# A change to a kernel

A Trainium2 kernel in raw Bass. Each change is traced through the code before it is run; then its result is given, and at the end why.

## The inputs

From the reference program:

~~~python
kernel_name = 'mk_flamingo_gated_d2_seqx_r4_1c288c'
~~~

The reference program's inputs, by name, type and shape:

~~~text
x: float32 [2, 512, 256]
ctx_768: float32 [2, 1024, 192]
mask_BxS2_bk0: bool [2, 1024]
g_xattn: float32 [2]
g_ffn: float32 [2]
L0_xattn_ln_x_g: float32 [192]
L0_xattn_ln_x_b: float32 [192]
L0_xattn_ln_l_g: float32 [256]
L0_xattn_ln_l_b: float32 [256]
L0_xattn_qn_g: float32 [64]
L0_xattn_kn_g: float32 [64]
L0_xattn_Wq: float32 [256, 256]
L0_xattn_Wkv: float32 [512, 192]
L0_xattn_Wlkv: float32 [512, 256]
L0_xattn_Wo: float32 [256, 256]
L0_xattn_bo: float32 [256]
L0_ffn_k0: bool [512, 1024]
L0_ffn_k1: bool [1024, 1024]
L0_ffn_k2: bool [1024, 256]
L0_ffn_s0: float32 []
L0_ffn_s1: float32 []
L0_ffn_s2: float32 []
L1_xattn_Wq: float32 [256, 1024]
L1_xattn_Wk: float32 [192, 1024]
L1_xattn_Wv: float32 [192, 1024]
L1_xattn_Wo: float32 [1024, 256]
L1_xattn_bo: float32 [256]
L1_ffn_gate_w: float32 [16, 256]
L1_ffn_gate_bias: float32 [16]
L1_ffn_w1: float32 [16, 192, 256]
L1_ffn_w2: float32 [16, 256, 192]
L1_ffn_w3: float32 [16, 192, 256]
L1_ffn_ws1: float32 [192, 256]
L1_ffn_ws2: float32 [256, 192]
L1_ffn_ws3: float32 [192, 256]
~~~

## The kernel

This version passes the check below. Parts that the changes do not touch are left out, as marked.

~~~python
from contextlib import ExitStack
import concourse.bass as bass
from concourse import mybir
from concourse.alu_op_type import AluOpType as ALU
F32 = mybir.dt.float32
F32R = mybir.dt.float32r
U8 = mybir.dt.uint8
U32 = mybir.dt.uint32
ACT = mybir.ActivationFunctionType
AX = mybir.AxisListType
P = 128
NB, S, D = 2, 512, 256
KT = D // P
TT = S // P
NCTX, DC = 1024, 192
DC1 = DC - P
CT = NCTX // P
DH = 64
NK0 = NCTX + S
NK1 = NCTX
HG = 4
NG1 = 1024 // DH // HG
UNITS = 16
BLOCKS = UNITS // 2
FF = 1024
MT = FF // P
E, EI = 16, 192
ET = 26
LN_EPS = 1e-5
SCALE = DH ** -0.5
# ... lines 31 to 37 stand in the diff
LN_BANKS = [(0, 1), (6, 7)]
W0 = {"q": 0, "lkv": 512, "kv": 1536, "wo": 2560}
W0_COLS = 3072
W1 = {"q": 0, "k": 512, "v": 1024, "wo": 1536}
W1_COLS = 2048
WE_COLS = 768
CHUNK = 1024
R_LN, R_W, R_XC = 0, 4096, 10240
R_AT = 2048
R_ATT0 = 14336
R_ATT1 = 18432
R_COLS = 40960
CONST = ["ln_x_g0", "ln_x_g1", "ln_x_b0", "ln_x_b1", "ln_l_g0", "ln_l_g1", "ln_l_b0", "ln_l_b1",
         "qn", "kn", "s0", "s1", "s2", "gx0", "gx1", "gf0", "gf1"]
NC_ = len(CONST)
def build(nc, x_d, ctx_d, ctxT_d, mask_d, cst_d, bo_d, gbias_d, w0_d, k0_d, k1_d, k2_d, w1_d, gw_d, we_d,
          eye_d, ones_d, iota_d, out_d, comb_d):
    with ExitStack() as stack:
        program(nc, stack, x_d, ctx_d, ctxT_d, mask_d, cst_d, bo_d, gbias_d, w0_d, k0_d, k1_d, k2_d, w1_d,
                gw_d, we_d, eye_d, ones_d, iota_d, out_d, comb_d)
def program(nc, stack, x_d, ctx_d, ctxT_d, mask_d, cst_d, bo_d, gbias_d, w0_d, k0_d, k1_d, k2_d, w1_d,
# ... lines 59 to 67 left out
    half_ones = sb("half_ones", [P, 2])
    tg = sb("tg", [P, 8])
    bo = sb("bo", [P, D])
    st6 = sb("st6", [P, 8, 6])
    mv = sb("mv", [P, 8, 2])
    rstd = sb("rstd", [P, 16])
    nmax = sb("nmax", [P, 8])
    sums = sb("sums", [P, 32])
    rr = sb("rr", [P, 128])
    FA = sb("FA", [P, 4096])
    FB = sb("FB", [P, 2816])
    wst = sb("wst", [P, 2048])
    xs = sb("xs", [P, 512])
    mvc = sb("mvc", [P, 8, 2])
    LNH0 = R[:, R_LN:R_LN + 1024].rearrange("p (k n) -> p k n", k=KT)
    LNL0 = R[:, R_LN + 1024:R_LN + 2048].rearrange("p (k n) -> p k n", k=KT)
    LNH = R[:, R_LN:R_LN + 2048].rearrange("p (k n) -> p k n", k=KT)
    LNL = R[:, R_LN + 2048:R_LN + 4096].rearrange("p (k n) -> p k n", k=KT)
# ... lines 86 to 91 stand in the diff
    late0 = [FA[:, 2048 + D * t:2048 + D * (t + 1)] for t in range(TT)]
    late1 = [FA[:, 2048:2304], FA[:, 2304:2560], FA[:, 3584:3840], FA[:, 3840:4096]]
    early = [wst[:, 1536:1792], wst[:, 1792:2048], xs[:, 0:256], xs[:, 256:512]]
    latent_aff = [[FA[:, 2560:3072], FA[:, 3072:3584]], [FA[:, 3584:4096], FA[:, 1024:1536]]]
    ctx_v = [buf[:, 0:CT * DC].rearrange("p (t n) -> p t n", t=CT) for buf in (FA, wst)]
    ctx_aff = [[FB[:, 1792 + 512 * kt:2304 + 512 * kt] for kt in range(2)],
               [FA[:, 1536 + 512 * kt:2048 + 512 * kt] for kt in range(2)]]
    PS = stack.enter_context(nc.psum_tensor("PS", [P, 8, 512], F32))
    class Attention:
        def __init__(self, layer):
            self.layer = layer
            nk = NK0 if layer == 0 else NK1
            self.nk, self.kt, self.ng, self.nb = nk, nk // P, nk // 512, nk // 512
            at = R_ATT0 if layer == 0 else R_ATT1
            def take(cols):
                nonlocal at
                at += cols
                return R[:, at - cols:at]
            self.q = take(HG * 512).rearrange("p (j n) -> p j n", j=HG)
            self.k = take(HG * nk).rearrange("p (j n) -> p j n", j=HG)
            self.q_lo = (take(1024) if layer == 1 else R[:, R_AT:R_AT + 1024]).rearrange("p (j n) -> p j n", j=2)
            self.v = take(self.kt * 512).rearrange("p (t h c) -> p t h c", h=HG, c=P)
            self.pt = [take(2 * self.kt * 256).rearrange("p (r t n) -> p r t n", r=2, t=self.kt) for _ in range(2)]
            if layer == 1:
# ... lines 116 to 119 left out
            self.probs = FA[:, 0:2 * nk].rearrange("p (r n) -> p r n", r=2)
            self.tmp = FA[:, 3072:3584].rearrange("p (r n) -> p r n", r=2)
            self.wo = (W0 if layer == 0 else W1)["wo"]
            self.score = [PS[:, 3 * r:3 * r + self.nb, :].rearrange("p b n -> p (b n)") for r in range(2)]
        def turn(self, u, g_):
            if g_ == 0:
                return PS[:, 6, :]
            return PS[:, 2, :] if self.layer == 1 else PS[:, 3 * (u % 2) + g_, :]
    L0, L1 = Attention(0), Attention(1)
    halves = [(slice(0, DH), slice(DH, P)), (slice(DH, P), slice(0, DH))]
    def key_block(i):
        return (i, slice(0, 512)) if i < 2 else ((i - 2) // 3, slice((i - 2) % 3 * 512, (i - 2) % 3 * 512 + 512))
    def key_low(eng, i, h):
        (rows, other), (p, cols) = halves[h], key_block(i)
        lo = L0.q_lo[rows, p, cols] if i < 2 else L0.k[other, 2 * p + h, cols]
        hi = (L0.q if i < 2 else L0.k)[rows, 2 * p + h, cols]
        return eng.tensor_tensor(lo, FA[rows, 512 * i:512 * i + 512], hi.bitcast(F32), ALU.subtract)
# ... lines 137 to 143 left out
    fw2 = R[:, 9216:9728].rearrange("p (r n) -> p r n", r=2)
    hf = FA[:, 0:1024].rearrange("p (r n) -> p r n", r=2)
    k0b = FA[:, 2560:3584].bitcast(U8).rearrange("p (k n) -> p k n", k=4)
    k12b = FB[:, 2048:2688].bitcast(U8).rearrange("p (r n) -> p r n", r=2)
    ew = [[R[:, R_W + 1536 * r + 768 * j:R_W + 1536 * r + 768 * (j + 1)] for j in range(2)] for r in range(2)]
    eh = R[:, 18432:20480].rearrange("p (r j n) -> p r j n", r=2, j=2)
    gw = [R[:, 9856 + 32 * j:9888 + 32 * j].rearrange("p (k n) -> p k n", k=KT) for j in range(2)]
    est = wst[:, 0:1536].rearrange("p (r n) -> p r n", r=2)
    silu = FA[:, 0:1024].rearrange("p (r n) -> p r n", r=2)
    hcomb = FA[:, 1024:2048].rearrange("p (r n) -> p r n", r=2)
    hful = FA[:, 2560:3584].rearrange("p (r n) -> p r n", r=2)
    comb = FB[:, 0:2048].rearrange("p (r n) -> p r n", r=2)
    gst = wst[:, 1536:1568]
    RT = FB[:, 2048:2816]
    comb_rows = [xs[0:E, :], FA[0:E, 3584:4096]]
    names = (
        "x_in0 x_in1 ctx_in mask_in cst_in bo_in w0_in0 w0_in1 w1_in k0_in k1_in0 k1_in1 ctxT_in0 ctxT_in1 gw_in we_in0 we_in1 comb_in0 comb_in1 "
        "comb_out stores zeroed gates bo_gated bo_added w0_split maskbias_ready "
# ... lines 162 to 168 stand in the diff
    s = {n: sem(n) for n in names}
    def first(eng, name, value):
        if not isinstance(value, int) or value > 0:
            eng.wait_ge(s[name], value)
    class Steps:
        def __init__(self, eng, name):
            self.eng, self.sem, self.base, self.n = eng, s[name], 0, 0
        def __call__(self, ins):
            self.n += 1
            ins.then_inc(self.sem, 1)
        def wait(self):
            self.eng.wait_ge(self.sem, self.base + self.n)
    mm = nc.tensor.matmul
    eye_ap = eye[:, :]
    def three(pairs):
        out = []
        for (ah, al), (bh, bl) in pairs:
            out += [(ah, bh), (al, bh), (ah, bl)]
        return out
    def group(out, passes, skip=False):
        for n, (a, b) in enumerate(passes):
            last = mm(out, a, b, start=(n == 0), stop=(n == len(passes) - 1), skip_group_check=skip)
        return last
    def wcol(layer, name, kt, width, a, b):
        off = (W0 if layer == 0 else W1)[name] + kt * width
        return off + a, off + b
    def wpair(layer, name, kt, width, a, b, rows=P):
        lo, hi = wcol(layer, name, kt, width, a, b)
        return WH[0:rows, lo:hi], WL[0:rows, lo:hi]
    def context_passes(layer, name, width, a, b, xc, c, z, weights_first):
        w0, w1 = wpair(layer, name, 0, width, a, b), wpair(layer, name, 1, width, a, b)
# ... lines 200 to 205 left out
    def _(sp):
        sp.sem_inc(s["f3_done"], AHEAD_F3)
        sp.sem_inc(s["e_y"], AHEAD_Y)
        sp.sem_inc(s["g_done"], AHEAD_G)
# ... lines 210 to 248 left out
        for c in range(2):
            sp.wait_ge(s["xc_lo"], c + 1)
# ... lines 251 to 254 left out
        sp.wait_ge(s["w1o_split"], 1)
        sp.dma_start(wst[:, 0:W1_COLS], w1_d[1]).then_inc(s["w1_in"], 16)
        with sp.Fori(0, NG1 - 2) as g:
            sp.wait_ge(s["w1o_split"], g + 2)
            sp.dma_start(wst[:, 0:W1_COLS], w1_d[bass.ds(g + 2, 1)].rearrange("g p n -> (g p) n")).then_inc(s["w1_in"], 16)
        sp.wait_ge(s["w1o_split"], NG1)
# ... lines 261 to 277 left out
        for r in range(2):
            sp.wait_ge(s["e_full"], 2 * r + 2)
            comb_load(2 * r, r, f"comb_in{r}")
        with sp.Fori(1, ET // 2 - 1) as i:
            for r in range(2):
                sp.wait_ge(s["e_split_out"], 2 * i + r + 1)
                sp.dma_start(est[:, r, :], we_d[bass.ds(2 * i + 2 + r, 1)].rearrange("g p n -> (g p) n")
                             ).then_inc(s[f"we_in{r}"], 16)
                sp.wait_ge(s["e_full"], 4 * i + 2 * r + 2)
                comb_load(4 * i + 2 * r, r, f"comb_in{r}")
        for t in range(NB * TT):
            sp.wait_ge(s["out_ready"], t + 1)
            sp.dma_start(out_d[t // TT, (t % TT) * P:(t % TT) * P + P, :], x[:, t, :]).then_inc(s["stores"], 16)
        sp.wait_ge(s["stores"], 16 * NB * TT)
    @block.gpsimd
    def _(pool):
        step = Steps(pool, "pool_step")
        g = nc.gpsimd
        def split(hi, lo, src):
# ... lines 297 to 302 stand in the diff
            name = "qk0_hi" if L.layer == 0 else "pj_hi"
            pool.wait_ge(s[name], count)
            for slot in range(HG):
                rows, other = halves[slot % 2]
                pool.sem_inc(s["pool_free"], 1)
                g.tensor_scalar(L.q[other, slot, :], L.q[rows, slot, :].bitcast(F32), 1.0, 0.0, ALU.mult,
                                ALU.add).then_inc(s["q_twice"], 1)
                pool.wait_ge(s["q_twice"], HG * C + slot + 1)
            pool.sem_inc(s["pool_free"], 1)
        for c in range(W0_COLS // CHUNK):
            pool.wait_ge(s[f"w0_in{c % 2}"], 16 * (c // 2 + 1))
            src = wst[:, (c % 2) * CHUNK:(c % 2) * CHUNK + CHUNK]
            last = split(WH[:, c * CHUNK:(c + 1) * CHUNK], WL[:, c * CHUNK:(c + 1) * CHUNK], src)
            if c == W0["kv"] // CHUNK + 1:
                step(last)
                step.wait()
                last = stack_low(W0["kv"] + 512, 512)
            last.then_inc(s["w0_split"], 1)
            if c == W0["kv"] // CHUNK + 1:
                pool.wait_ge(s["w0_split"], c + 1)
        for b in range(NB):
# ... lines 324 to 330 left out
            g.tensor_scalar(XC0[0][DC1:P, 1, :], XC0[0][0:DC1, 1, :].bitcast(F32), 1.0, 0.0, ALU.mult,
                            ALU.add).then_inc(s["cx_twice"], 1)
            pool.wait_ge(s["cx_twice"], b + 1)
# ... lines 334 to 341 left out
        for m in range(MT):
# ... lines 343 to 348 left out
            if m == 1:
                for c in range(4):
                    kt, h = c // 2, c % 2
                    pool.wait_ge(s[f"ctxT_in{h}"], 16 if kt == 0 else 48)
                    cols = slice(1024 * h, 1024 * h + 1024)
                    split(XC1[0][:, kt, cols], XC1[1][:, kt, cols], FB[:, cols]).then_inc(s["xc_lo"], 1)
                pool.wait_ge(s["w1_in"], 16)
                n = W1["wo"]
                step(split(WH[:, 0:n], WL[:, 0:n], wst[:, 0:n]))
                step.wait()
                stack_low(W1["k"] + 256, 256)
                stack_low(W1["v"] + 256, 256).then_inc(s["w1q_split"], 1)
                pool.wait_ge(s["w1q_split"], 1)
                split(WH[:, n:W1_COLS], WL[:, n:W1_COLS], wst[:, n:W1_COLS]).then_inc(s["w1o_split"], 1)
        for b in range(NB):
            pool.wait_ge(s["ln_xn"], 2 * NB + NB + b + 1)
            pool.wait_ge(s["bo_gated"], 2)
            for t in range(TT):
                last = g.tensor_tensor(x[:, b * TT + t, :], x[:, b * TT + t, :], bo[:, :], ALU.add)
# ... lines 368 to 375 stand in the diff
            pool.sem_inc(s["pool_free"], 1)
            g.tensor_scalar(WH[:, 0:n], wst[:, 0:n], 1.0, 0.0, ALU.mult, ALU.add).then_inc(s["pool_step"], 1)
            pool.wait_ge(s["pool_step"], step.n + 3 * (i - 1) + 1)
            g.tensor_tensor(WL[:, 0:n], wst[:, 0:n], WH[:, 0:n].bitcast(F32), ALU.subtract).then_inc(s["pool_step"], 1)
            pool.wait_ge(s["pool_step"], step.n + 3 * (i - 1) + 2)
            pool.sem_inc(s["pool_free"], 1)
            stack_low(W1["k"] + 256, 256)
# ... lines 383 to 388 stand in the diff
            pool.wait_ge(s["pool_step"], step.n + 3 * (i - 1) + 3)
            g.tensor_tensor(WL[:, n:W1_COLS], wst[:, n:W1_COLS], WH[:, n:W1_COLS].bitcast(F32),
                            ALU.subtract).then_inc(s["w1o_split"], 1)
# ... lines 392 to 397 stand in the diff
        pool.wait_ge(s["at_lo"], 4 + 4 * NG1)
        g.memset(comb, 1.0).then_inc(s["ones_set"], 1)
        base = step.n
        with pool.Fori(0, ET // 2) as i:
            for r in range(2):
                pool.wait_ge(s[f"we_in{r}"], 16 * i + 16)
                if r == 1:
                    pool.wait_ge(s["wo_done"], 4 + 4 * NG1)
                pool.wait_ge(s["g_done"], AHEAD_G + 4 * i + 2 * r - 2)
                pool.sem_inc(s["pool_free"], 1)
                g.tensor_scalar(ew[r][0][:, 0:512], est[:, r, 0:512], 1.0, 0.0, ALU.mult, ALU.add).then_inc(s["pool_step"], 1)
                pool.wait_ge(s["pool_step"], base + 4 * i + 2 * r + 1)
                g.tensor_tensor(ew[r][1][:, 0:512], est[:, r, 0:512], ew[r][0][:, 0:512].bitcast(F32),
                                ALU.subtract).then_inc(s["e_split_in"], 1)
                pool.wait_ge(s["e_y"], AHEAD_Y + 4 * i + 2 * r - 2)
                pool.sem_inc(s["pool_free"], 1)
                g.tensor_scalar(ew[r][0][:, 512:768], est[:, r, 512:768], 1.0, 0.0, ALU.mult, ALU.add).then_inc(s["pool_step"], 1)
                pool.wait_ge(s["pool_step"], base + 4 * i + 2 * r + 2)
                g.tensor_tensor(ew[r][1][:, 512:768], est[:, r, 512:768], ew[r][0][:, 512:768].bitcast(F32),
                                ALU.subtract).then_inc(s["e_split_out"], 1)
    @block.tensor
    def _(pe):
        def ln_turn(n, banks, tokens=xn):
            pe.wait_ge(s["ln_xn"], n)
            for kt in range(KT):
                for t in range(TT):
                    last = nc.tensor.transpose(PS[:, banks[kt], t * P:t * P + P], tokens[t][:, kt * P:kt * P + P], eye_ap)
            last.then_inc(s["ln_turned"], 1)
        def scores(L, C, u, n):
            U0 = UNITS * C
            G0 = L.ng * UNITS * C if L.layer == 0 else 32 * C + 32
            p, h, qt = u // 8, (u // 2) % 2, ((u // 4) % 2) * 2 + u % 2
            rows = slice(DH * h, DH * h + DH)
            if n == 0:
                first(pe, "expd", U0 + u - 1)
            elif L.layer == 0 and u >= 2:
                pe.wait_ge(s["p_lo"], G0 + L.ng * (u - 2) + n + 1)
            tok, keys = slice(qt * P, qt * P + P), slice(n * 512, n * 512 + 512)
# ... lines 436 to 442 left out
        def attention(L, b, C, filler=None):
            U0, K0 = UNITS * C, BLOCKS * C
            G0 = L.ng * UNITS * C if L.layer == 0 else 32 * C + 32
            def turn(u, g_):
# ... lines 447 to 449 left out
                if L.layer == 1 or g_ == 0:
                    first(pe, "p_lo", G - L.ng + 1)
# ... lines 452 to 456 left out
            def values(k, half):
                hd = 2 * (k // 4) + k % 2
                if half == 0:
                    pe.wait_ge(s["p_lo"], G0 + L.ng * (2 * k + 2))
                    first(pe, "o_sum", K0 + k)
# ... lines 462 to 465 left out
                                  start=(kt == 0 and j == 0), stop=(kt == L.kt - 1 and j == 1))
                if half == 1:
                    last.then_inc(s["pv_done"], 1)
            if L.layer == 0:
                pe.wait_ge(s["q_twice"], HG * C + HG)
                pe.wait_ge(s["qk0_lo"], 8 * b + 5)
                pe.wait_ge(s["qk0_lo_pool"], 8 * b + 5)
                pe.wait_ge(s["qk0_scaled"], 8 * b + 8)
                for u in (0, 1):
                    if u == 1:
                        pe.wait_ge(s["v0_lo"], 12 * b + 12)
                    for n in range(L.nb):
                        scores(L, C, u, n)
            first(pe, "x_att", 2 * C - 1)
            for u in range(UNITS + 2):
                if u < UNITS:
                    for g_ in range(L.ng):
                        turn(u, g_)
# ... lines 484 to 489 stand in the diff
                        scores(L, C, u + 2, 1)
                elif filler:
                    filler(u)
                if u == 2:
                    first(pe, "x_att", 2 * C)
                    if L.layer == 1:
                        pe.wait_ge(s["ln_lo"], 4 * NB + 4)
                if u >= 2:
                    values(u // 2 - 1, u % 2)
                if u + 2 < UNITS and L.layer == 0:
                    scores(L, C, u + 2, 1)
                    scores(L, C, u + 2, 2)
        def out_rows(C):
            pe.wait_ge(s["rspread"], 2 * C + 2)
            for p in range(2):
                for qt in range(TT):
                    c = 512 * p + P * qt
                    last = mm(PS[:, 2 + 3 * p, qt * P:qt * P + P], FA[:, c:c + P], eye_ap, start=True, stop=True)
# ... lines 508 to 530 left out
        for b in range(NB):
            pe.wait_ge(s["ln_lo"], 2 * b + 2)
            pe.wait_ge(s["cx_lo"], 4 * b + 4)
            pe.wait_ge(s["cx_twice"], b + 1)
# ... lines 535 to 634 left out
        def project(b, J0, jobs, order=range(14), banks=PROJ_BANKS):
            for n in jobs:
                j = order[n]
                if n >= 4:
                    pe.wait_ge(s["pj_lo"], J0 + n - 3)
                out = PS[:, banks[n], :]
# ... lines 641 to 650 left out
                group(out, passes).then_inc(s["pj_done"], 1)
# ... lines 652 to 659 left out
        def heads(g_, more):
            for b in range(NB):
                C = 2 * g_ + b + 2
                nxt = b == 0 or more
                J1 = 28 * g_ + 14 * (b + 1)
                def next_projections(u):
                    if u < UNITS - 1 or u > UNITS:
                        return
                    if u == UNITS - 1 and b == 1:
                        pe.wait_ge(s["w1q_split"], g_ + 2)
                    pe.wait_ge(s["expd"], UNITS * C + u)
                    project(1 - b, J1, range(2) if u == UNITS - 1 else range(2, 4))
                attention(L1, b, C, next_projections if nxt else None)
                if nxt:
                    project(1 - b, J1, range(4, 6))
# ... lines 675 to 678 left out
                if nxt:
                    project(1 - b, J1, range(6, 8))
                    first_scores(C + 1, J1, 0)
                    pe.wait_ge(s["at_norm"], 2 * C + 2)
                    project(1 - b, J1, range(8, 14))
# ... lines 684 to 686 left out
                if b == 0:
                    pe.wait_ge(s["w1o_split"], g_ + 1)
                out_project(L1, b, C)
                if nxt:
                    first_scores(C + 1, J1, 1)
        def first_scores(C, J1, u):
            if u == 0:
                pe.wait_ge(s["q_twice"], HG * C + HG)
            pe.wait_ge(s["pj_lo"], J1 + (14 if u else 6))
            for n in range(L1.nb):
                scores(L1, C, u, n)
        pe.wait_ge(s["w1q_split"], 1)
        pe.wait_ge(s["xc_lo"], 4)
        pe.wait_ge(s["f_act"], 4 * MT)
        project(0, 0, range(12), FIRST_ORDER, FIRST_BANKS)
        pe.wait_ge(s["pj_lo"], 10)
        ln_turn(3 * NB + 1, LN_BANKS[0])
        pe.wait_ge(s["ln_lo"], 4 * NB + 2)
        project(0, 0, range(12, 14), FIRST_ORDER, FIRST_BANKS)
        pe.wait_ge(s["x_ffn"], NB)
        pe.wait_ge(s["pj_lo"], 14)
# ... lines 708 to 710 left out
        with pe.Fori(0, NG1 - 1) as g_:
            heads(g_, True)
        heads(NG1 - 1, False)
        def zero_banks(w):
            return mm(PS[:, w, :], zero, LNH[:, 0, 0:512], start=True, stop=False, skip_group_check=True)
        def gate_up(j, tile, r, h):
            if h == 0:
                pe.wait_ge(s["e_split_in"], tile + 1)
            first(pe, "e_full", j - 1)
# ... lines 720 to 739 left out
        pe.wait_ge(s["x_att"], 4 + 4 * NG1)
# ... lines 741 to 771 left out
    def _(act):
        a_ = nc.scalar.activation
        col = {n: cst[:, i:i + 1] for i, n in enumerate(CONST)}
        def ln_root(n, cols=TT):
            act.wait_ge(s["ln_var"], n)
            a_(rstd[:, 8:8 + cols], rstd[:, 0:cols], ACT.Sqrt).then_inc(s["ln_std"], 1)
        def ln_split(n, b, dst, banks=None):
            act.wait_ge(s["ln_turned"], n)
            for kt in range(KT):
                a_(dst[:, kt, b * S:b * S + S], PS[:, (banks or LN_BANKS[b])[kt], :], ACT.Copy).then_inc(s["ln_hi"], 1)
        def exp(L, C, u):
            U0 = UNITS * C
            G0 = L.ng * UNITS * C if L.layer == 0 else 32 * C + 32
            if u == 0:
                first(act, "rsum", C)
                first(act, "rbc", 2 * C)
            act.wait_ge(s["maxed"], U0 + u + 1)
            first(act, "turned", G0 + L.ng * (u - 1))
            a_(L.probs[:, u % 2, :], L.score[u % 2], ACT.Exp, bias=nmax[:, u % 2:u % 2 + 1], scale=1.0,
               accum_out=sums[:, u:u + 1]).then_inc(s["expd"], 1)
        def attention(L, b, C, filler=None):
            U0, K0 = UNITS * C, BLOCKS * C
            G0 = L.ng * UNITS * C if L.layer == 0 else 32 * C + 32
            def out_copy(k):
                h = k % 2
                act.wait_ge(s["pv_done"], K0 + k + 1)
                first(act, "o_sum", K0 + k - 1)
                a_(L.tmp[DH * h:DH * h + DH, k % 2, :], PS[0:DH, 7, 0:256], ACT.Copy).then_inc(s["o_tmp"], 1)
            if L.layer == 0:
                exp(L, C, 0)
            for u in range(UNITS + 3):
                if filler:
                    filler(u)
                if u >= 4 and u % 2 == 0:
                    out_copy(u // 2 - 2)
                if u < UNITS:
                    for g_ in range(L.ng):
                        G = G0 + L.ng * u + g_
                        act.wait_ge(s["turned"], G + 1)
                        if g_ == 0:
                            first(act, "pv_done", K0 + u // 2 - 1)
                        a_(L.pt[0][:, (u // 2) % 2, 4 * g_:4 * g_ + 4, (u % 2) * P:(u % 2) * P + P],
                           L.turn(u, g_).rearrange("p (t n) -> p t n", t=4), ACT.Copy).then_inc(s["p_hi"], 1)
                if u + 1 < UNITS:
                    exp(L, C, u + 1)
        def out_hi(L, b, C):
            for p in range(2):
                act.wait_ge(s["at_norm"], 2 * C + p + 1)
                a_(L.at[b][0][:, p, :], at32[:, p, :], ACT.Copy).then_inc(s["at_hi"], 1)
        act.wait_ge(s["cst_in"], 80)
        a_(tg[:, 0:4], cst[:, CONST.index("gx0"):CONST.index("gx0") + 4], ACT.Tanh).then_inc(s["gates"], 1)
        def context_root(b):
            act.wait_ge(s["cx_var"], b + 1)
            a_(rr[:, CT:2 * CT], rr[:, 0:CT], ACT.Sqrt).then_inc(s["cx_std"], 1)
        def latents(b):
            act.wait_ge(s["ln_turned"], b + 1)
            for kt in range(KT):
                gain = dict(bias=col[f"ln_l_b{kt}"], scale=col[f"ln_l_g{kt}"])
                a_(latent_aff[b][kt], PS[:, kt, :], ACT.Identity, **gain).then_inc(s["ln_aff"], 1)
                a_(LNH0[:, kt, :], PS[:, kt, :], ACT.Identity, **gain).then_inc(s["ln_hi"], 1)
        def context(b, i):
            gg, kt = i // 2, i % 2
            rows = P if kt == 0 else DC1
            act.wait_ge(s["cx_turned"], 4 * b + i + 1)
            first(act, "cx_lo", 4 * b + i - 1)
            src = PS[0:rows, CTX_BANKS[i], :]
            gain = dict(bias=col[f"ln_x_b{kt}"][0:rows], scale=col[f"ln_x_g{kt}"][0:rows])
            a_(ctx_aff[b][kt][0:rows, :], src, ACT.Identity, **gain).then_inc(s["cx_aff"], 1)
            a_(XC0[0][0:rows, kt, gg * 512:gg * 512 + 512], src, ACT.Identity, **gain).then_inc(s["cx_hi"], 1)
# ... lines 841 to 846 left out
        for b in range(NB):
            for i in range(8):
                act.wait_ge(s["qk0_done"], 8 * b + i + 1)
                a_(FA[:, 512 * i:512 * i + 512], PS[:, i % 4, :], ACT.Copy).then_inc(s["qk0_raw"], 1)
                first(act, "qk0_ss", 8 * b + i - 1)
                a_(FB[:, 1792 + 512 * (i % 2):2304 + 512 * (i % 2)], PS[:, i % 4, :], ACT.Square).then_inc(s["qk0_sq"], 1)
# ... lines 853 to 860 left out
            a_(rr[:, 64:128], PS[:, 4, 0:64], ACT.Sqrt).then_inc(s["qk0_norm"], 1)
            def value_hi(t):
                act.wait_ge(s["v0_done"], 12 * b + t + 1)
                a_(L0.v[:, t, :, 0:DH], PS[:, 5 + t % 3, 0:256].rearrange("p (h c) -> p h c", h=HG),
                   ACT.Copy).then_inc(s["v0_hi"], 1)
            for t in range(3):
                value_hi(t)
            for i in range(8):
                value_hi(3 + i)
                act.wait_ge(s["qk0_scaled"], 8 * b + i + 1)
                p, cols = key_block(i)
                for h, (rows, other) in enumerate(halves):
                    last = a_((L0.q if i < 2 else L0.k)[rows, 2 * p + h, cols], FA[rows, 512 * i:512 * i + 512], ACT.Copy)
# ... lines 874 to 881 left out
                    else:
                        ln_split(NB + 1, 0, LNH)
            attention(L0, b, b, next_norm)
            out_hi(L0, b, b)
            if b == 0:
                for i in range(4):
                    context(1, i)
        for j in range(2 * MT):
            if j == 2:
                ln_root(2 * NB + 2)
            elif j == 6:
                ln_split(NB + 2, 1, LNH)
            act.wait_ge(s["f1_done"], j + 1)
            if j >= 2:
                act.wait_ge(s["f_lo"], j - 1)
            a_(hf[:, j % 2, :], PS[:, j % 4, :], ACT.Relu, scale=tg[:, 4:5]).then_inc(s["f_act"], 1)
        with act.Fori(0, MT // 2) as i:
            for c in range(4):
# ... lines 900 to 906 stand in the diff
                src = PS[:, banks[n], :]
                if j < 6:
                    for h, (rows, other) in enumerate(halves):
                        if j < 2:
                            ins = a_(L1.q[rows, 2 * j + h, :], src[rows, :], ACT.Copy, scale=SCALE)
                        else:
                            p, c = (j - 2) // 2, (j - 2) % 2 * 512
# ... lines 914 to 919 stand in the diff
                C = 2 * g_ + b + 2
# ... lines 921 to 944 stand in the diff
        with act.Fori(0, NG1 - 1) as g_:
            heads(g_, True)
        heads(NG1 - 1, False)
        def job(j, c):
            act.wait_ge(s["g_done"], AHEAD_G + j + 1)
            a_(silu[:, c % 2, :], PS[:, 2 * (c % 2), :], ACT.Silu).then_inc(s["e_silu"], 1)
            act.wait_ge(s["e_full"], j + 1)
            act.wait_ge(s["e_y"], AHEAD_Y + j - 1)
            a_(eh[:, c % 2, 0, :], hful[:, c % 2, :], ACT.Copy).then_inc(s["e_hi"], 1)
        ln_root(4 * NB + 2)
        job(0, 0)
        ln_split(3 * NB + 2, 1, LNH)
        act.wait_ge(s["gate_done"], 2)
        a_(wst[:, 1728:1856], PS[:, 3, 0:P], ACT.Sigmoid).then_inc(s["gate_sig"], 1)
        for c in range(1, 4):
            job(c, c)
        with act.Fori(1, ET // 2) as i:
            for c in range(4):
                job(4 * i + c, c)
    @block.vector
    def _(dve):
        step = Steps(dve, "dve_step")
        v = nc.vector
        def inc(ins, name):
            ins.then_inc(s[name], 1)
        def statistics(src, tiles, means, var, inv):
            for t in range(tiles):
                last = v.bn_stats(st6[:, t, :], src(t))
# ... lines 973 to 981 left out
        def norm_statistics(src):
            inc(statistics(src, TT, mv, rstd[:, 4:8], rstd[:, 0:TT]), "ln_var")
        def norm_apply(n, src, dst=xn):
            dve.wait_ge(s["ln_std"], n)
            for t in range(TT):
                last = v.tensor_scalar(dst[t], src(t), mv[:, t, 0:1], rstd[:, 8 + t:9 + t], ALU.subtract, ALU.mult)
            inc(last, "ln_xn")
        def norm(n, b, src, dst=xn):
            norm_statistics(src)
            norm_apply(n, src, dst)
# ... lines 992 to 994 left out
        def context_apply(b):
            dve.wait_ge(s["cx_std"], b + 1)
            for t in range(CT):
                last = v.tensor_scalar(ctx_v[b][:, t, :], ctx_v[b][:, t, :], mvc[:, t, 0:1], rr[:, CT + t:CT + t + 1],
                                       ALU.subtract, ALU.mult)
# ... lines 1000 to 1002 left out
        def split_norm(n, b, banks=None):
            for kt in range(KT):
                dve.wait_ge(s["ln_hi"], 2 * (n - 1) + kt + 1)
                cols = slice(b * S, b * S + S)
                inc(v.tensor_tensor(LNL[:, kt, cols], PS[:, (banks or LN_BANKS[b])[kt], :], LNH[:, kt, cols].bitcast(F32), ALU.subtract), "ln_lo")
        def maximum(L, C, u):
            U0 = UNITS * C
            r = u % 2
            if L.layer == 0:
                dve.wait_ge(s["scored_context"], U0 + u + 1)
                first(dve, "expd", U0 + u - 1)
# ... lines 1014 to 1020 left out
            else:
                dve.wait_ge(s["scored"], U0 + u + 1)
                first(dve, "expd", U0 + u - 1)
                inc(v.tensor_reduce(nmax[:, r:r + 1], L.score[r], AX.X, ALU.max, negate=True), "maxed")
        def attention(L, b, C, filler=None):
            U0, K0 = UNITS * C, BLOCKS * C
            G0 = L.ng * UNITS * C if L.layer == 0 else 32 * C + 32
            def split(u):
                for g_ in range(L.ng):
# ... lines 1030 to 1032 left out
                    inc(v.tensor_tensor(lo, turned, hi.bitcast(F32), ALU.subtract), "p_lo")
            def out_sum(k):
                p, qh, h = k // 4, (k // 2) % 2, k % 2
                dve.wait_ge(s["o_tmp"], K0 + k + 1)
                if k == 0:
                    first(dve, "at_hi", 2 * C)
                rows = slice(DH * h, DH * h + DH)
                inc(v.tensor_tensor(at32[rows, p, qh * 256:qh * 256 + 256], PS[DH:P, 7, 0:256], L.tmp[rows, k % 2, :],
                                    ALU.add), "o_sum")
            def spread_sums():
                dve.wait_ge(s["expd"], U0 + UNITS)
                inc(v.reciprocal(rr[:, 0:UNITS], sums[:, 0:UNITS]), "rsum")
                dve.wait_ge(s["rsum"], C + 1)
                dve.wait_ge(s["turned"], G0 + L.ng * UNITS)
                for p in range(2):
                    for qh in range(2):
                        src = rr[:, 8 * p + 4 * qh:8 * p + 4 * qh + 4].rearrange("p (h q) -> p q h", h=2)
                        dst = FA[:, 512 * p + 256 * qh:512 * p + 256 * qh + 256].rearrange("p (q h c) -> p q h c", q=2, h=2)
                        last = v.tensor_copy(dst, src.unsqueeze(3).to_broadcast([P, 2, 2, DH]))
                    inc(last, "rspread")
            if L.layer == 0:
                maximum(L, C, 0)
            for u in range(UNITS + 3):
                if u + 1 < UNITS:
                    maximum(L, C, u + 1)
                if filler:
                    filler(u)
                if u >= 4 and u % 2 == 0:
                    out_sum(u // 2 - 2)
                if u < UNITS:
                    split(u)
                if u == UNITS - 1:
                    spread_sums()
        def out_norm(L, C):
            dve.wait_ge(s["o_sum"], BLOCKS * C + BLOCKS)
            for p in range(2):
                dve.wait_ge(s["rbc"], 2 * C + p + 1)
                inc(v.tensor_tensor(at32[:, p, :], PS[:, 2 + 3 * p, :], at32[:, p, :], ALU.mult), "at_norm")
        def out_lo(L, b, C):
            for p in range(2):
                dve.wait_ge(s["at_hi"], 2 * C + p + 1)
                inc(v.tensor_tensor(L.at[b][1][:, p, :], at32[:, p, :], L.at[b][0][:, p, :].bitcast(F32), ALU.subtract), "at_lo")
        def out_add(L, b, C):
            first(dve, "x_att", 2 * C)
            for w in range(2):
                dve.wait_ge(s["wo_done"], 2 * C + w + 1)
                xt = x[:, b * TT + 2 * w:b * TT + 2 * w + 2, :].rearrange("p t n -> p (t n)")
                inc(v.scalar_tensor_tensor(xt, PS[:, 6 + w, :], tg[:, L.layer:L.layer + 1], xt, ALU.mult, ALU.add), "x_att")
        dve.wait_ge(s["cst_in"], 80)
        dve.wait_ge(s["gates"], 1)
        s0 = CONST.index("s0")
        step(v.tensor_scalar(tg[:, 4:5], cst[:, s0:s0 + 1], 4.0, None, ALU.mult))
        step(v.tensor_scalar(tg[:, 5:6], cst[:, s0 + 1:s0 + 2], 2.0, None, ALU.mult))
        step(v.tensor_tensor(tg[:, 6:7], cst[:, s0 + 2:s0 + 3], tg[:, 2:3], ALU.mult))
        q_ = CONST.index("qn")
        step(v.tensor_scalar(tg[:, 7:8], cst[:, q_:q_ + 1], SCALE, None, ALU.mult))
        def latents_lo(b):
            for kt in range(KT):
                dve.wait_ge(s["ln_hi"], 2 * b + kt + 1)
                inc(v.tensor_tensor(LNL0[:, kt, :], latent_aff[b][kt],
                                    LNH0[:, kt, :].bitcast(F32), ALU.subtract), "ln_lo")
        def context_lo(b, i):
            gg, kt = i // 2, i % 2
            rows = P if kt == 0 else DC1
            cols = slice(gg * 512, gg * 512 + 512)
            dve.wait_ge(s["cx_hi"], 4 * b + i + 1)
            inc(v.tensor_tensor(XC0[1][0:rows, kt, cols], ctx_aff[b][kt][0:rows, :],
                                XC0[0][0:rows, kt, cols].bitcast(F32), ALU.subtract), "cx_lo")
# ... lines 1101 to 1116 left out
        for b in range(NB):
# ... lines 1118 to 1136 left out
            def value_lo(t):
                dve.wait_ge(s["v0_hi"], 12 * b + t + 1)
                inc(v.tensor_tensor(L0.v[:, t, :, DH:P], PS[:, 5 + t % 3, 0:256].rearrange("p (h c) -> p h c", h=HG),
                                    L0.v[:, t, :, 0:DH].bitcast(F32), ALU.subtract), "v0_lo")
# ... lines 1141 to 1149 left out
            for i in range(8 + 1):
                if i + 1 < 8:
                    spread(i + 1)
                if i < 8:
                    dve.wait_ge(s["qk0_rb"], 8 * b + i + 1)
                    gain = tg[:, 7:8] if i < 2 else cst[:, q_ + 1:q_ + 2]
                    raw = FA[:, 512 * i:512 * i + 512]
# ... lines 1157 to 1178 left out
            else:
                dve.wait_ge(s["k0_in"], 16)
                for kt in range(KT):
                    inc(v.tensor_tensor(fw0[:, kt, :], k0b[:, kt, :], k0b[:, KT + kt, :], ALU.subtract), "fw0_ready")
# ... lines 1183 to 1185 left out
        def ffn_split(j, r, hi, lo):
# ... lines 1187 to 1189 left out
            inc(v.tensor_tensor(lo, hf[:, r, :], hi.bitcast(F32), ALU.subtract), "f_lo")
        for j in range(2 * MT):
            h, m = j // MT, j % MT
            if j == 6:
                split_norm(NB + 2, 1)
            ffn_split(j, j % 2, h1[0][:, m, h * 512:h * 512 + 512], h1[1][:, m, h * 512:h * 512 + 512])
        with dve.Fori(0, MT // 2) as i:
            for c in range(4):
                dve.wait_ge(s["f3_done"], AHEAD_F3 + 4 * i + c - 1)
                ffn_split(2 * MT + 4 * i + c, c % 2, fh2[:, c % 2, 0, :], fh2[:, c % 2, 1, :])
        def x_update(gate, name, banks=range(4)):
            for w in banks:
                xt = x[:, 2 * w:2 * w + 2, :].rearrange("p t n -> p (t n)")
                last = v.scalar_tensor_tensor(xt, PS[:, 4 + w, :], tg[:, gate:gate + 1], xt, ALU.mult, ALU.add)
                if name == "out_ready":
                    last.then_inc(s[name], 2)
            return last
        def project_lo(J0, jobs, order=range(14), banks=PROJ_BANKS):
# ... lines 1208 to 1213 stand in the diff
                        if j < 2:
                            ins = v.scalar_tensor_tensor(L1.q_lo[rows, j, :], src[rows, :], SCALE,
                                                         L1.q[rows, 2 * j + h, :].bitcast(F32), ALU.mult, ALU.subtract)
                        else:
                            p, cols = (j - 2) // 2, slice((j - 2) % 2 * 512, (j - 2) % 2 * 512 + 512)
                            ins = v.tensor_tensor(L1.k[other, 2 * p + h, cols], src[rows, :],
                                                  L1.k[rows, 2 * p + h, cols].bitcast(F32), ALU.subtract)
                else:
                    ins = v.tensor_tensor(L1.v[:, j - 6, :, DH:P], src[:, 0:256].rearrange("p (h c) -> p h c", h=HG),
                                          L1.v[:, j - 6, :, 0:DH].bitcast(F32), ALU.subtract)
                inc(ins, "pj_lo")
        def heads(g_, more):
            for b in range(NB):
                C = 2 * g_ + b + 2
                nxt = b == 0 or more
                J1 = 28 * g_ + 14 * (b + 1)
                def next_projections(u):
                    project_lo(J1, {UNITS: range(2), UNITS + 1: range(2, 4)}.get(u, ()))
                def next_norm(u):
                    if u == 1:
# ... lines 1234 to 1239 stand in the diff
                    split_norm(3 * NB + 1, 0)
                if nxt:
                    project_lo(J1, range(4, 6))
                out_norm(L1, C)
                if nxt:
                    project_lo(J1, range(6, 8))
                    maximum(L1, C + 1, 0)
                    project_lo(J1, range(8, 10))
                out_lo(L1, b, C)
                if nxt:
                    project_lo(J1, range(10, 14))
                out_add(L1, b, C)
        dve.wait_ge(s["bo_in"], 32)
        inc(v.tensor_scalar(bo[:, :], bo[:, :], tg[:, 1:2], None, ALU.mult), "bo_gated")
        def ffn_out(b):
            dve.wait_ge(s["f3_done"], AHEAD_F3 + 2 * MT - 1 + b)
            inc(x_update(6, "x_ffn", range(2 * b, 2 * b + 2)), "x_ffn")
        ffn_out(0)
# ... lines 1258 to 1260 left out
        project_lo(0, range(4), FIRST_ORDER, FIRST_BANKS)
        ffn_out(1)
        project_lo(0, range(4, 12), FIRST_ORDER, FIRST_BANKS)
        split_norm(2 * NB + 1, 0)
        project_lo(0, range(12, 14), FIRST_ORDER, FIRST_BANKS)
# ... lines 1266 to 1269 left out
        maximum(L1, NB, 0)
        split_norm(2 * NB + 2, 1, SPARE_BANKS)
        dve.wait_ge(s["bo_added"], 2 * NB)
        with dve.Fori(0, NG1 - 1) as g_:
            heads(g_, True)
        heads(NG1 - 1, False)
# ... lines 1276 to 1284 left out
        def job_low(j, c):
            h = c % 2
            dve.wait_ge(s["e_hi"], j + 1)
            inc(v.tensor_tensor(eh[:, h, 1, :], hful[:, h, :], eh[:, h, 0, :].bitcast(F32), ALU.subtract), "e_lo")
        dve.wait_ge(s["x_att"], 4 + 4 * NG1)
# ... lines 1290 to 1301 left out
        def do(ins):
            step(ins)
# ... lines 1304 to 1345 left out
        chosen = FA[:, 2048:2560].rearrange("p (t k e) -> p t k e", t=NT, k=4)
# ... lines 1347 to 1372 left out
def kernel(**inputs):
# ... lines 1374 to 1377 left out
    def pack(*parts):
        out = []
        for w in parts:
            rows, cols = w.shape
            tiles = -(-rows // 128)
            full = np.zeros((tiles * 128, cols), w.dtype)
# ... lines 1384 to 1386 left out
            out.append(full.reshape(tiles, 128, cols).transpose(1, 0, 2).reshape(128, tiles * cols))
# ... lines 1388 to 1431 left out
~~~

## The check

Each version is built for the chip and then run in the instruction-level simulator with its race detector on. The run must end, and the outputs must be finite and agree with the reference within bounds. A version can fail by a data race, a semaphore race, a deadlock, NaN or inf, wrong values, a read of memory that it has not written, or a refusal by the build. The simulator fills memory that was never written with NaN and refuses most reads of bytes that still belong to an earlier tile.

## Change 1, to the kernel above

~~~diff
--- before.py
+++ after.py
@@ -31,7 +31,7 @@
 BIG = 3.0e38
 PROJ_BANKS = [0, 1, 3, 4, 0, 1, 3, 4, 2, 5, 3, 4, 2, 5]
 AHEAD_F3, AHEAD_Y, AHEAD_G = 2, 4, 4
-FIRST_ORDER = [2, 3, 4, 5, 6, 7, 8, 9, 10, 11, 12, 13, 0, 1]
+FIRST_ORDER = [2, 3, 6, 7, 4, 5, 8, 9, 10, 11, 12, 13, 0, 1]
 FIRST_BANKS = [0, 1, 2, 3, 0, 1, 2, 3, 0, 1, 2, 3, 2, 3]
 SPARE_BANKS = (5, 7)
 CTX_BANKS = [3, 4, 2, 5]
@@ -86,6 +86,7 @@
     XC0 = [R[:, R_XC + 2048 * j:R_XC + 2048 * (j + 1)].rearrange("p (k n) -> p k n", k=2) for j in range(2)]
     XC1 = [R[:, R_XC + 4096 * j:R_XC + 4096 * (j + 1)].rearrange("p (k n) -> p k n", k=2) for j in range(2)]
     zero = R[:, 9728:9728 + P]
+    pair1_keys = [FA[:, 2560:3072], FA[:, 3584:4096]]
     WH = R[:, R_W:R_W + W0_COLS]
     WL = R[:, R_W + W0_COLS:R_W + 2 * W0_COLS]
     xn = [FA[:, 1536 + D * t:1536 + D * (t + 1)] for t in range(TT)]
@@ -162,7 +163,7 @@
         "ln_var ln_std ln_xn ln_turned ln_aff ln_hi ln_lo cx_var cx_std cx_xn cx_turned cx_aff cx_hi cx_lo "
         "qk0_done qk0_raw qk0_sq qk0_ss qk0_norm qk0_rr qk0_spread qk0_rb qk0_scaled qk0_hi qk0_lo qk0_lo_pool v0_done v0_hi v0_lo "
         "scored_context scored maxed expd turned p_hi p_lo pv_done o_tmp o_sum rsum rspread rbc at_norm at_hi at_lo wo_done x_att "
-        "q_twice cx_twice pj_done pj_hi pj_lo w1q_split w1o_split xc_hi xc_lo "
+        "q_twice k_lo cx_twice pj_done pj_hi pj_lo w1q_split w1o_split xc_hi xc_lo "
         "fw0_ready fw1_ready f1_done f2_done f_act f_hi f_lo f3_done x_ffn "
         "ones_set gw_split gate_done gate_sig rt_comb rt_turned rt_copied e_split_in e_split_out g_done u_done e_comb e_silu e_full e_hi e_lo e_y "
         "out_ready dve_step act_step pool_step pool_free").split()
@@ -297,6 +298,14 @@
             step(g.tensor_scalar(hi, src, 1.0, 0.0, ALU.mult, ALU.add))
             step.wait()
             return g.tensor_tensor(lo, src, hi.bitcast(F32), ALU.subtract)
+        def pair1_low(C, count):
+            for n in range(2):
+                pool.wait_ge(s["pj_hi"], count + n)
+                for h, (rows, other) in enumerate(halves):
+                    cols = slice(512 * n, 512 * n + 512)
+                    g.tensor_tensor(L1.k[other, 2 + h, cols], pair1_keys[n][rows, :], L1.k[rows, 2 + h, cols].bitcast(F32),
+                                    ALU.subtract).then_inc(s["k_lo"], 1)
+                    pool.wait_ge(s["k_lo"], 4 * (C - 2) + 2 * n + h + 1)
         def stack_low(c, n):
             return g.tensor_scalar(WH[DC1:P, c:c + n], WL[DC1:P, c:c + n].bitcast(F32), 1.0, 0.0, ALU.mult, ALU.add)
         def copy_queries(L, C, count):
@@ -368,8 +377,10 @@
             last.then_inc(s["bo_added"], 1)
         pool.wait_ge(s["bo_added"], 2 * NB)
         copy_queries(L1, 2, 14)
+        pair1_low(2, 5)
         with pool.Fori(1, NG1) as i:
             copy_queries(L1, 2 * i + 1, 28 * i - 14 + 2)
+            pair1_low(2 * i + 1, 28 * i - 14 + 5)
             pool.wait_ge(s["w1_in"], 16 * i + 16)
             pool.wait_ge(s["pj_done"], 28 * i)
             n = W1["wo"]
@@ -383,6 +394,7 @@
             stack_low(W1["v"] + 256, 256).then_inc(s["w1q_split"], 1)
             pool.wait_ge(s["w1q_split"], i + 1)
             copy_queries(L1, 2 * i + 2, 28 * i + 2)
+            pair1_low(2 * i + 2, 28 * i + 5)
             pool.wait_ge(s["wo_done"], 4 + 4 * i)
             pool.sem_inc(s["pool_free"], 1)
             g.tensor_scalar(WH[:, n:W1_COLS], wst[:, n:W1_COLS], 1.0, 0.0, ALU.mult, ALU.add).then_inc(s["pool_step"], 1)
@@ -392,6 +404,7 @@
             pool.wait_ge(s["w1o_split"], i + 1)
         step.n += 3 * (NG1 - 1)
         copy_queries(L1, 2 * NG1 + 1, 28 * NG1 - 14 + 2)
+        pair1_low(2 * NG1 + 1, 28 * NG1 - 14 + 5)
         pool.wait_ge(s["gw_in"], 16)
         pool.wait_ge(s["pj_done"], 28 * NG1)
         split(gw[0].rearrange("p k n -> p (k n)"), gw[1].rearrange("p k n -> p (k n)"), gst).then_inc(s["gw_split"], 1)
@@ -484,6 +497,8 @@
                 if L.layer == 0 and u + 2 == UNITS // 2:
                     pe.wait_ge(s["qk0_lo"], 8 * b + 8)
                     pe.wait_ge(s["qk0_lo_pool"], 8 * b + 8)
+                if L.layer == 1 and u + 2 == UNITS // 2:
+                    pe.wait_ge(s["k_lo"], 4 * (C - 1))
                 if u + 2 < UNITS:
                     scores(L, C, u + 2, 0)
                     if L.layer == 1:
@@ -900,7 +915,7 @@
                 act.wait_ge(s["f2_done"], 4 * i + c + 1)
                 act.wait_ge(s["f_lo"], 2 * MT + 4 * i + c - 1)
                 a_(hf[:, c % 2, :], PS[:, c, :], ACT.Relu, scale=tg[:, 5:6]).then_inc(s["f_act"], 1)
-        def project_hi(J0, jobs, order=range(14), banks=PROJ_BANKS):
+        def project_hi(C, J0, jobs, order=range(14), banks=PROJ_BANKS):
             for n in jobs:
                 j = order[n]
                 act.wait_ge(s["pj_done"], J0 + n + 1)
@@ -914,6 +929,9 @@
                             ins = a_(L1.k[rows, 2 * p + h, c:c + 512], src[rows, :], ACT.Copy)
                 else:
                     ins = a_(L1.v[:, j - 6, :, 0:DH], src[:, 0:256].rearrange("p (h c) -> p h c", h=HG), ACT.Copy)
+                if j in (4, 5):
+                    first(act, "k_lo", 4 * (C - 2))
+                    ins = a_(pair1_keys[j - 4], src, ACT.Copy)
                 ins.then_inc(s["pj_hi"], 1)
         def heads(g_, more):
             for b in range(NB):
@@ -921,24 +939,24 @@
                 nxt = b == 0 or more
                 J1 = 28 * g_ + 14 * (b + 1)
                 def next_projections(u):
-                    project_hi(J1, {UNITS: range(2), UNITS + 1: range(2, 4)}.get(u, ()))
+                    project_hi(C + 1, J1, {UNITS: range(2), UNITS + 1: range(2, 4)}.get(u, ()))
                 def next_norm(u):
                     if u == 2:
                         ln_root(4 * NB + 1)
                 attention(L1, b, C, next_projections if nxt else next_norm)
                 if nxt:
-                    project_hi(J1, range(4, 10))
+                    project_hi(C + 1, J1, range(4, 10))
                     exp(L1, C + 1, 0)
                 else:
                     ln_split(3 * NB + 1, 0, LNH)
                 out_hi(L1, b, C)
                 if nxt:
-                    project_hi(J1, range(10, 14))
-        project_hi(0, range(1), FIRST_ORDER, FIRST_BANKS)
+                    project_hi(C + 1, J1, range(10, 14))
+        project_hi(NB, 0, range(1), FIRST_ORDER, FIRST_BANKS)
         ln_root(3 * NB + 1)
-        project_hi(0, range(1, 12), FIRST_ORDER, FIRST_BANKS)
+        project_hi(NB, 0, range(1, 12), FIRST_ORDER, FIRST_BANKS)
         ln_split(2 * NB + 1, 0, LNH)
-        project_hi(0, range(12, 14), FIRST_ORDER, FIRST_BANKS)
+        project_hi(NB, 0, range(12, 14), FIRST_ORDER, FIRST_BANKS)
         ln_root(3 * NB + 2)
         exp(L1, NB, 0)
         ln_split(2 * NB + 2, 1, LNH, SPARE_BANKS)
@@ -1208,6 +1226,9 @@
             for n in jobs:
                 j = order[n]
                 dve.wait_ge(s["pj_hi"], J0 + n + 1)
+                if j in (4, 5):
+                    dve.sem_inc(s["pj_lo"], 1)
+                    continue
                 src = PS[:, banks[n], :]
                 if j < 6:
                     for h, (rows, other) in enumerate(halves):
@@ -1234,6 +1255,7 @@
                         dve.wait_ge(s["x_att"], 2 * C)
                         norm_statistics(x_tiles(0))
                     elif u == 4:
+                        dve.wait_ge(s["k_lo"], 4 * (C - 1))
                         norm_apply(4 * NB + 1, x_tiles(0), late0)
                 attention(L1, b, C, next_projections if nxt else next_norm)
                 if not nxt:
~~~

### Trace

1. Hunks in order.
- `FIRST_ORDER` exchanges jobs: n=2,3 become j=6,7 and n=4,5 become j=4,5; `FIRST_BANKS` is unchanged.
- New `pair1_keys`: FA columns 2560:3072 and 3584:4096.
- New semaphore `k_lo`.
- New Pool function `pair1_low(C, count)`: waits `pj_hi`, writes `L1.k[other, 2 + h, cols]`, adds four to `k_lo`.
- Five code sites follow `copy_queries` with `pair1_low`, except that the first three are C=2, 2i+1 and 2i+2, and the last is 2*NG1+1 (four calls in all).
- PE: layer 1 waits `k_lo >= 4*(C-1)` before the scores of u=8.
- ACT: `project_hi` takes C; j=4,5 add a full-bank copy into `pair1_keys`, which now carries `pj_hi`.
- DVE: `project_lo` replaces the subtraction for j=4,5 with `dve.sem_inc(s["pj_lo"], 1)`; the last `next_norm` waits `k_lo` before writing `late0`.

The "five" above is wrong: the diff has four call sites.

2. Are the job counts right? In the normal order j=n, so j=4 is n=4 and raises `pj_hi` to J+5, and j=5 raises it to J+6. In the first projection J=0, and the new order also puts j=4,5 at n=4,5, so `pair1_low(2, 5)` waits 5 and 6. Loop i=1: C=3, J1=14, count 28-14+5=19; then C=4, J1=28, count 33. i=3: C=7, count 75 (J1=70), then C=8, count 89 (J1=84). NG1=1024/64/4=4, so the final call is C=9, count 103 (J1=98). All match `J1 = 28 * g_ + 14 * (b + 1)`. The query jobs stay at n=12,13 in the first order, so `copy_queries(L1, 2, 14)` still fits.

3. Does `k_lo` count correctly? C=2 gives 1..4, C=3 gives 5..8, C=9 gives 29..32. Pool's own wait is `4*(C-2)+2n+h+1`: 1,2,3,4 for C=2. PE waits 4 for C=2, 8 for C=3, 32 for C=9. ACT's `first(act, "k_lo", 4*(C-2))` skips at C=2 and waits 4 at C=3, exactly the end of Pool's earlier reads of the staging columns. One engine increments it, with a wait after each operation. This count closes.

4. Can the new Pool work close a cycle? At C=3 Pool needs `pj_hi` 19 and 20. ACT reaches them after PE jobs 4 and 5 and `k_lo >= 4`, already given by C=2. Pool then does the weight split. At C=4, Pool needs `pj_hi` 34 before it waits `wo_done >= 8`; PE runs jobs 4,5 for C=4 before the C=3 `out_project`, so the order agrees. The PE wait for `k_lo` 12 lies within attention C=4, after those jobs. No cycle among the printed waits.

5. Are operands legal and written? `pair1_keys[n][rows, :]` and `L1.k[rows, 2+h, cols]` are SBUF, same 64 rows; output is the other half, 512 columns. GpSimd cannot touch PSUM, and here has none. ACT writes the two high halves, then the full copy that increments; ScalarE is strict FIFO, and the existing two-half jobs already signal only their second half. The subtraction is raw minus rounded high part, the same value as before. Old low keys: PE has issued all its scores for C before projection jobs 4,5 of C+1, and matmuls complete in order, so `pj_done`, then `pj_hi`, order Pool's overwrite.

6. Do the staging columns collide? Layer 1 probabilities use FA 0:2048, `tmp` 3072:3584, reciprocal spread 0:1024, `xn` 1536:2560. None touches 2560:3072 or 3584:4096. `late0` covers 2048:3072, and its last-head write now waits `k_lo` 32. `late1` covers 3584:4096; the destination of norm 3*NB+2 is in omitted lines and cannot be checked. The final `late1` use after the heads would follow the same DVE wait. `hful` and `comb_rows` come later.

7. What does the DVE replacement do to `pj_lo`? Earlier every increment was attached to a DVE operation and arrived in job order. Now:
`dve.wait_ge(s["pj_hi"], J0 + n + 1)`
`dve.sem_inc(s["pj_lo"], 1)`
`continue`.
The increment is a semaphore operation by itself. The Trainium skill, on PSUM under engine and sequencer instructions, says such operations run on the sequencer, which waits only for prior engine instructions to be dispatched. Thus increment n=4 is not ordered after completion of DVE job n=3.

8. Does the `pj_hi` wait supply that order indirectly? Take the first projection, J0=0. DVE dispatches job 3 after `pj_hi >= 4`. PE job 4 needs only `pj_lo >= 1` (job 0), since its wait is `J0 + n - 3`. ACT finishes job 4 after `pj_done`, its own earlier jobs, and no wait on DVE job 3. Hence `pj_hi = 5` needs only DVE job 0. Between jobs 3 and 4 stands `ffn_out(1)`, which waits `f3_done` and issues two updates, but no printed line there waits for job 3 or an update to finish.

9. Who consumes the count? PE job 7 waits `pj_lo >= 4` and writes `FIRST_BANKS[7]`=3, the bank DVE job 3 reads. Intended increments are jobs 0,1,2,3. With jobs 0,1,2 plus the free-standing increment of job 4, the wait is also met. PE may then write bank 3 while DVE job 3 reads it. Similarly job 6 waits 3 and reuses bank 2, which jobs 0,1 plus an early increment can open.

10. Do the loop trips have the missing order? For C=3, J1=14: jobs 2,3 run at filler UNITS+1, then `split` no longer runs; `out_sum(7)` at u=18 waits `o_tmp`, which comes from ACT and `pv_done`, not from DVE job 3. `out_norm`'s wait on `o_sum` would cover job 3 through FIFO, but it follows `project_lo(J1, range(4, 6))`. PE job 7 waits 18 and reuses `PROJ_BANKS[7]`=4, same as job 3. The lines before PE's `range(6, 8)` are partly omitted, yet the first projection already shows the ambiguity as one call `range(12)`.

11. Would timing hide it? ACT for job 4 does three activations, so on a usual schedule DVE job 3 has probably ended and values stay right. That does not order the increments. The `pool_free` increments are no comparison: no printed wait uses that semaphore. The startup increments by SP on `f3_done`, `e_y` and `g_done` are credits rather than claims that an earlier operation has ended. The waits for `pj_lo >= J1+6` need both detached increments and all four operations, or a later FIFO operation, so these are safe.

12. Weighing: sizes, counts, slot reuse and deadlock all close, apart from the unseen norm destination. The fault met first is the `pj_lo` wait of PE jobs 6 and 7 in the first projection, which a detached increment can satisfy in place of an unfinished DVE operation. The same hole permits a PSUM data race, but the ambiguous wait precedes it. The forecast is a semaphore race, with the remaining doubt being whether the detector treats a DVE semaphore instruction as ordered behind earlier DVE operations.

Verdict before the run: it fails with a semaphore race (chance of passing: 36 in 100).

### Result

The version failed with a semaphore race.

~~~text
SemaphoreRace: DVE (I-8539) increments semaphore 179:pj_lo from 4 to 5 and is not ordered after PE (I-2757)'s wait for it >= 2, which can be met by DVE (I-8530) (incremented it to 2) and also by this update: on hardware the wait may pass after either.
~~~

## Trying a fix

Steps 7 to 9 found it. DVE I-8539 is the detached job 4 increment, 4 to 5; PE I-2757 is job 5's wait for 2, met by I-8530. A wait for `J0 + n` must precede each detached `pj_lo` increment, for jobs 4 and 5 alike, in every projection.

~~~diff
--- before.py
+++ after.py
@@ -1228,4 +1228,5 @@
                 dve.wait_ge(s["pj_hi"], J0 + n + 1)
                 if j in (4, 5):
+                    dve.wait_ge(s["pj_lo"], J0 + n)
                     dve.sem_inc(s["pj_lo"], 1)
                     continue
~~~

Before the detached increment DVE now waits until all `J0 + n` earlier increments have landed, so increment 5 follows the two that PE counted. The count is exact in both orders, and its missing increments come only from DVE operations already issued, so no cycle arises. What remains is a hidden race on the staging columns, where the destination of norm `3*NB+2` stands in left-out lines; most evidence favours a pass. Chance of passing: 82 in 100.

The patched version passed the check.

The pass confirms that the added wait orders the detached increments; the patched version was not run on a chip. The patch cures the fault. DVE gives up running past job 3's unfinished operation. "for jobs 4 and 5 alike" overstates: job 5's increment already follows job 4's wait in program order. "come only from DVE operations already issued" is false there: job 5 also counts the detached increment 5.

## Why change 1 failed

The message shows the rule: an update ordered neither after a wait nor after the increments that the wait counted may stand in for one of them. The Trainium skill, in "PSUM — Partial Sum Buffer", adds that a sequencer-only increment waits for dispatch, not completion. Before the change every `pj_lo` increment sat on a DVE operation in strict FIFO. By the skill's rule a chip could be harmed too: PE may overwrite a bank being read. The detached increment of job 4 follows PE's job 4, but PE waits for 2 only afterwards, before job 5, so the increment is not ordered after that wait either.

The trace in hindsight. Steps 7 and 8 decided it: a detached increment, and `pj_hi` 5 needing only DVE job 0.

Step 12 is false in "The fault met first is the `pj_lo` wait of PE jobs 6 and 7": the reported wait is that of job 5, which reuses bank 1 from job 1. Step 9 names jobs 7 and 6 and misses job 5. Step 1's "Five code sites" is four, as it corrects itself.

The result settles step 12's doubt: the checker does not treat the DVE semaphore instruction as ordered behind earlier DVE operations. The PSUM race named second is closed in the patched version by the same added wait. Step 6's unseen norm destination rested on left-out lines; the run of the patched version reports no fault there.

To carry over. When a bare `sem_inc` takes the place of an increment that an operation carried, take every wait that the new increment could help to meet, starting with the lowest. Where the wait does not count the increment and it could stand in for one that the wait counted, the increment must be ordered after that wait, or after the increments that the wait counted; the program order of one engine's sequencer does not order it after the completion of that engine's earlier operations.
